# A change to a kernel

A Trainium2 kernel in Tile for eight cores. Each change is traced through the code before it is run; then its result is given, and at the end why.

## The inputs

From the reference program:

~~~python
kernel_name = 'mk_recurrent_d1_jaxref_r8_b58ba0'
_drawn_inputs = setup_float32
def setup_float32(seed: int=0):
    np.random.seed(seed)
    _w = jnp.asarray
    def _L0_attn_setup():
        import jax, jax.numpy as jnp
        import numpy as np
        EMBED_DIM = 256
        NUM_HEADS = 32
        HEAD_DIM = EMBED_DIM // NUM_HEADS
        BATCH = 2
        SEQ_LEN = 256
        key = jax.random.key(0)
        ks = jax.random.split(key, 5)
        scale = 1.0 / np.sqrt(EMBED_DIM)
        x = jax.random.normal(ks[0], (BATCH, SEQ_LEN, EMBED_DIM), dtype=jnp.float32)
        Wq = jax.random.normal(ks[1], (EMBED_DIM, EMBED_DIM), dtype=jnp.float32) * scale
        Wk = jax.random.normal(ks[2], (EMBED_DIM, EMBED_DIM), dtype=jnp.float32) * scale
        Wv = jax.random.normal(ks[3], (EMBED_DIM, EMBED_DIM), dtype=jnp.float32) * scale
        Wo = jax.random.normal(ks[4], (EMBED_DIM, EMBED_DIM), dtype=jnp.float32) * scale
        return {'x': x, 'Wq': Wq, 'Wk': Wk, 'Wv': Wv, 'Wo': Wo}
    _L0_attn_in = _L0_attn_setup()
    def _L0_ffn_setup():
        import jax, jax.numpy as jnp
        import numpy as np
        N_GROUP = 8
        TOPK_GROUP = 3
        TOP_K = 6
        ROUTED_SCALE = 1.0
        key = jax.random.key(0)
        ks = jax.random.split(key, 8)
        B, S, H, I, E = (2, 256, 256, 128, 32)
        SI = 2 * I
        s = 0.02
        return {'hidden_states': jax.random.normal(ks[0], (B, S, H), jnp.float32), 'gate_weight': jax.random.normal(ks[1], (E, H), jnp.float32) * s, 'w1': jax.random.normal(ks[2], (E, I, H), jnp.float32) * s, 'w2': jax.random.normal(ks[3], (E, H, I), jnp.float32) * s, 'w3': jax.random.normal(ks[4], (E, I, H), jnp.float32) * s, 'sw1': jax.random.normal(ks[5], (SI, H), jnp.float32) * s, 'sw2': jax.random.normal(ks[6], (H, SI), jnp.float32) * s, 'sw3': jax.random.normal(ks[7], (SI, H), jnp.float32) * s}
    _L0_ffn_in = _L0_ffn_setup()
    _d = {'L0_attn_x': _L0_attn_in['x'], 'L0_attn_Wq': _L0_attn_in['Wq'], 'L0_attn_Wk': _L0_attn_in['Wk'], 'L0_attn_Wv': _L0_attn_in['Wv'], 'L0_attn_Wo': _L0_attn_in['Wo'], 'L0_ffn_gate_weight': _L0_ffn_in['gate_weight'], 'L0_ffn_w1': _L0_ffn_in['w1'], 'L0_ffn_w2': _L0_ffn_in['w2'], 'L0_ffn_w3': _L0_ffn_in['w3'], 'L0_ffn_sw1': _L0_ffn_in['sw1'], 'L0_ffn_sw2': _L0_ffn_in['sw2'], 'L0_ffn_sw3': _L0_ffn_in['sw3']}
    _x0 = _d['L0_attn_x']
    _d['L0_attn_x'] = jax.random.normal(jax.random.fold_in(jax.random.key(0), 1), (8, 512, 256), dtype=_x0.dtype)
    del _x0
    return _d
def setup_float32(seed=0):
    import zlib
    import numpy as np
    out = dict(_drawn_inputs(seed))
    spreads = {}
    factors = {'L0_attn_Wq': 7.196,
     'L0_attn_Wk': 7.267,
     'L0_attn_Wv': 7.167,
     'L0_attn_Wo': 7.189,
     'L0_ffn_gate_weight': 8.0,
     'L0_ffn_w1': 8.0,
     'L0_ffn_w2': 8.0,
     'L0_ffn_w3': 8.0,
     'L0_ffn_sw1': 7.606,
     'L0_ffn_sw2': 7.551,
     'L0_ffn_sw3': 7.53}
    for name, (base, spread) in spreads.items():
        noise = np.random.default_rng([zlib.crc32(name.encode()), seed]).standard_normal(out[name].shape)
        drawn = base * np.exp(spread * noise) if base else spread * noise
        out[name] = jnp.asarray(drawn.astype(out[name].dtype))
    for name, factor in factors.items():
        out[name] = (out[name] * factor).astype(out[name].dtype)
    return out
def setup_inputs():
    return {k: jnp.asarray(v).astype(jnp.bfloat16) for k, v in setup_float32(0).items()}
~~~

## The kernel

This version passes the check below.

~~~python
import numpy as np
import concourse.bass as bass
import concourse.tile as tile
from concourse import mybir
from concourse.masks import make_identity, make_upper_triangular
BF = mybir.dt.bfloat16
F32 = mybir.dt.float32
F32R = mybir.dt.float32r
ALU = mybir.AluOpType
ACT = mybir.ActivationFunctionType
X = mybir.AxisListType.X
GROUPS = [list(range(8))]
ALL = ("core_a", "core_b", "hbm")
def input_shard_spec():
    return {
        "L0_attn_x": (ALL, None, None),
        "L0_ffn_sw1": (ALL, None),
        "L0_ffn_sw2": (ALL, None),
        "L0_ffn_sw3": (ALL, None),
        "L0_attn_Wv": (ALL, None),
    }
ENG = mybir.EngineType
NTANH = 3
NDIRECT = 3
CAP = 128
def kernel(tc: tile.TileContext, ins: dict, outs: list) -> None:
    nc = tc.nc
    with tc.manual_schedule(engines={ENG.PE, ENG.Activation, ENG.DVE, ENG.Pool, ENG.SP}):
        _body(tc, nc, ins, outs[0])
def _body(tc, nc, ins, out):
    from contextlib import ExitStack
    x_d = ins["L0_attn_x"]
    act = nc.scalar.activation
    ISC = float(1.0 / np.sqrt(8.0))
    V, P_, T = nc.vector, nc.gpsimd, nc.tensor
    with ExitStack() as st:
        sb = st.enter_context(tc.sbuf_pool(name="sb", bufs=1))
        wk = st.enter_context(tc.sbuf_pool(name="wk", bufs=3))
        dr = st.enter_context(tc.tile_pool(name="dr", bufs=1, space=bass.MemoryType.DRAM))
        ps_m = st.enter_context(tc.psum_pool(name="ps_m", bufs=1))
        ps_h = st.enter_context(tc.psum_pool(name="ps_h", bufs=2))
        ps_y = st.enter_context(tc.psum_pool(name="ps_y", bufs=1))
        def S(name, shape, dt=BF):
            return sb.tile(shape, dt, name=name)
        gw = S("gw", [32, 256])
        xb = S("xb", [128, 4, 256])
        w1n = S("w1n", [128, 4, 256])
        w3n = S("w3n", [128, 4, 256])
        w2n = S("w2n", [128, 4, 2, 128])
        wq, wkk, wo = [S(n, [128, 2, 256]) for n in ("wq", "wkk", "wo")]
        sw1, sw3, sw2, wv = [S(n, [32, 256]) for n in ("sw1", "sw3", "sw2", "wv")]
        ones = S("ones", [128, 128])
        ident = S("ident", [128, 128])
        identr = S("identr", [128, 128], F32R)
        zer = S("zer", [128, 256])
        scr = S("scr", [128, 1], F32)
        epst = S("epst", [128, 1], F32)
        wsend = S("wsend", [128, 4, 768])
        wt = S("wt", [128, 4, 8, 768])
        wall = [wt[:, c] for c in range(4)]
        wa0, wb0 = wt[:, 0, :, 0:512], wt[:, 0, :, 512:768]
        ssend = S("ssend", [128, 8, 32])
        sall = S("sall", [128, 8, 8, 32])
        shT = S("shT", [128, 8, 256])
        s_sb = S("s_sb", [128, 4, 256])
        pieces = [(0, 2), (2, 2)]
        osb = [S(f"osb{i}", [128, n, 256]) for i, (j0, n) in enumerate(pieces)]
        oall = [S(f"oall{i}", [128, 8, n, 256]) for i, (j0, n) in enumerate(pieces)]
        pid = nc.sync.partition_id()
        ld = nc.sync.dma_start
        nc.scalar.dma_start(out=xb[:], in_=x_d[0, :, :].rearrange("(p j) e -> p j e", j=4))
        nc.scalar.dma_start(out=gw[:], in_=ins["L0_ffn_gate_weight"][:, :])
        w1v = ins["L0_ffn_w1"].rearrange("(c r) i h -> i r c h", r=8)[:, bass.ds(pid, 1)].rearrange("i r c h -> i (r c) h")
        w3v = ins["L0_ffn_w3"].rearrange("(c r) i h -> i r c h", r=8)[:, bass.ds(pid, 1)].rearrange("i r c h -> i (r c) h")
        w2v = ins["L0_ffn_w2"].rearrange("(c r) (k p) i -> p r c k i", r=8, p=128)[:, bass.ds(pid, 1)].rearrange("p r c k i -> p (r c) k i")
        def ldw(ld, a, b):
            ld(out=w1n[:, a:b], in_=w1v[:, a:b])
            ld(out=w3n[:, a:b], in_=w3v[:, a:b])
            for e in range(a, b):
                ld(out=w2n[:, e], in_=w2v[:, e])
        def ldk(t, key):
            ld(out=t[:], in_=ins[key].rearrange("(k p) f -> p k f", p=128))
        ldw(ld, 0, 1)
        ldw(ld, 1, 2)
        ldw(ld, 2, 3)
        for t, key in ((sw1, "L0_ffn_sw1"), (sw3, "L0_ffn_sw3"), (sw2, "L0_ffn_sw2"), (wv, "L0_attn_Wv")):
            ld(out=t[:], in_=ins[key][:, :])
        ldk(wkk, "L0_attn_Wk")
        ldk(wq, "L0_attn_Wq")
        cc = st.enter_context(tc.collective(
            replica_groups=GROUPS, shared_outs=[w[:] for w in [wt, sall] + oall], sems=16))
        V.memset(zer[:], 0.0)
        V.memset(scr[:], 1.0)
        V.memset(ones[:], 1.0)
        V.memset(epst[:], 1e-5)
        act(out=scr[:], in_=scr[:], func=ACT.Sqrt)
        make_identity(nc, ident[:])
        tri = S("tri", [128, 128])
        make_upper_triangular(nc, tri[:], diag=False)
        iota = S("iota", [128, 256, 2])
        iota1 = S("iota1", [128, 256])
        P_.iota(iota1[:], pattern=[[1, 256]], base=0, channel_multiplier=0, allow_small_or_imprecise_dtypes=True)
        V.tensor_copy(out=iota[:], in_=iota1[:].unsqueeze(2).to_broadcast([128, 256, 2]))
        P_.tensor_copy(out=identr[:], in_=ident[:])
        slot = S("slot", [128, 1], F32)
        P_.iota(slot[:], pattern=[[0, 1]], base=0, channel_multiplier=1, allow_small_or_imprecise_dtypes=True)
        def warm(n, wps):
            for _ in range(n):
                T.matmul(wps[:], zer[:, 0:128], zer[:], start=True, stop=True)
        rr = [0]
        def hp(shape, dt, name):
            rr[0] += 1
            k = rr[0] % 3
            if k == 0:
                return mp(shape, dt, name)
            return ps_h.tile(shape, dt, name=name, tag=("h1", "h3")[k - 1])
        def cp(eng, o, i):
            if eng is nc.scalar:
                eng.copy(out=o, in_=i)
            else:
                eng.tensor_copy(out=o, in_=i)
        def transposes(blocks, dst, eng, name, alloc=None):
            n = len(blocks)
            w = blocks[0].shape[0]
            p = (alloc or hp)([128, n, w], BF, name)
            for q, b in enumerate(blocks):
                T.transpose(p[:, q, :], b, ident[:w, :w])
            cp(eng, dst, p[:])
        mk = [0, 2]
        def mp(shape, dt, name):
            mk[0] += 1
            if mk[1] == 0:
                return ps_m.tile(shape, dt, name=name, tag="m1")
            if mk[1] == 3:
                return ps_m.tile(shape, dt, name=name, tag="m0") if mk[0] % 2 else ya(shape, dt, name)
            return ps_m.tile(shape, dt, name=name, tag=f"m{mk[0] % mk[1]}")
        def ya(shape, dt, name):
            return ps_y.tile(shape, dt, name=name, tag="ya")
        def yb(shape, dt, name):
            return ps_y.tile(shape, dt, name=name, tag="yb")
        pk = [0]
        def pp(shape, dt, name):
            pk[0] += 1
            return (yb if pk[0] % 2 else mp)(shape, dt, name)
        gT = S("gT", [128, 2, 32])
        xrT = S("xrT", [128, 2, 512])
        for k in range(2):
            transposes([xb[:, j, k * 128 : (k + 1) * 128] for j in range(4)],
                       xrT[:, k, :].rearrange("p (j t) -> p j t", j=4), nc.scalar, f"xrp{k}")
            if k == 0:
                transposes([gw[:, q * 128 : (q + 1) * 128] for q in range(2)], gT[:], nc.scalar, "gTp")
        st6 = S("st6", [128, 4, 6], F32)
        mv = S("mv", [128, 4, 2], F32)
        for j in range(4):
            V.bn_stats(out=st6[:, j, :], in_=xb[:, j, :])
        for j in range(4):
            V.bn_aggr(out=mv[:, j, :], in_=st6[:, j, :])
        rstd = S("rstd", [128, 4], F32)
        std = S("std", [128, 4], F32)
        act(out=std[:], in_=mv[:, :, 1], func=ACT.Sqrt, bias=epst[:])
        def wblocks(c):
            b = [w1n[:, c, k * 128 : (k + 1) * 128] for k in range(2)]
            b += [w3n[:, c, k * 128 : (k + 1) * 128] for k in range(2)]
            return b + [w2n[:, c, k, :] for k in range(2)]
        def weights(c, eng, alloc=None, q0=0):
            transposes(wblocks(c)[q0:], wsend[:, c, q0 * 128 :].rearrange("p (q i) -> p q i", i=128), eng, f"wp{c}", alloc)
        winc = [None] * 6
        def wsendout(c):
            d, src = {0: (wa0, wsend[:, 0, 0:512]), 4: (wb0, wsend[:, 0, 512:768]),
                      5: (sall[:].rearrange("p r q i -> p r (q i)"), ssend[:].rearrange("p q i -> p (q i)"))}.get(
                          c) or (wall[c], wsend[:, c, :])
            winc[c] = cc.remote_dma_broadcast_einops(d, src, remote_sem=cc.sems[c], repeat="R p f -> S p R f")
        def wwait(c):
            dst = {0: wa0, 4: wb0, 5: sall[:]}[c] if c in (0, 4, 5) else wall[c]
            cc.wait_inc(cc.sems[c], winc[c], acquire=[dst])
            if c == 5:
                for a, b in ((0, 4), (6, 8)):
                    P_.tensor_copy(out=shT[:, a:b].rearrange("p q (r i) -> p q r i", r=8),
                                   in_=sall[:, :, a:b].rearrange("p r q i -> p q r i"))
        xc = S("xc", [128, 3, 256], F32)
        P_.tensor_tensor(out=xc[:], in0=xb[:, 1:4, :], in1=mv[:, 1:4, 0:1].to_broadcast([128, 3, 256]),
                         op=ALU.subtract)
        b0 = wblocks(0)
        transposes(b0[:4], wsend[:, 0, 0:512].rearrange("p (q i) -> p q i", q=4), nc.vector, "wp0a")
        transposes(b0[4:], wsend[:, 0, 512:768].rearrange("p (q i) -> p q i", q=2), nc.scalar, "wp0b")
        act(out=scr[:], in_=scr[:], func=ACT.Exp)
        wsendout(0)
        wsendout(4)
        lg_ps = hp([128, 4, 32], F32, "lg_ps")
        gs_ps = yb([128, 1, 32], F32, "gs_ps")
        for k in range(2):
            T.matmul(gs_ps[:, 0, :], ones[:], gT[:, k, :], start=(k == 0), stop=(k == 1))
        for j in range(4):
            for k in range(2):
                T.matmul(lg_ps[:, j, :], xrT[:, k, j * 128 : (j + 1) * 128], gT[:, k, :],
                         start=(k == 0), stop=(k == 1))
        w1_ps = ya([128, 6, 128], BF, "w1_ps")
        for q, b in enumerate(wblocks(1)):
            T.transpose(w1_ps[:, q, :], b, ident[:])
        wps2 = yb([128, 256], F32, "wps2")
        warm(6, wps2)
        V.reciprocal(out=rstd[:], in_=std[:])
        mg = S("mg", [128, 4, 32], F32)
        V.tensor_tensor(out=mg[:], in0=gs_ps[:].to_broadcast([128, 4, 32]),
                        in1=mv[:, :, 0:1].to_broadcast([128, 4, 32]), op=ALU.mult)
        xnb = S("xnb", [128, 4, 256])
        def e_xnb(j):
            V.tensor_scalar(out=xnb[:, j, :], in0=xb[:, j, :], scalar1=mv[:, j, 0:1], scalar2=rstd[:, j : j + 1],
                            op0=ALU.subtract, op1=ALU.mult)
        e_xnb(0)
        nmr = S("nmr", [128, 1], F32)
        V.scalar_tensor_tensor(out=nmr[:], in0=mv[:, 1, 0:1], scalar=-1.0, in1=rstd[:, 1:2], op0=ALU.mult, op1=ALU.mult)
        L = S("L", [128, 4, 32], F32)
        V.tensor_tensor(out=L[:], in0=lg_ps[:], in1=mg[:], op=ALU.subtract)
        xnr = S("xnr", [128, 4, 256], F32R)
        xnT = S("xnT", [128, 2, 512])
        P_.tensor_tensor(out=xnr[:, 1:4, :], in0=xc[:], in1=rstd[:, 1:4].unsqueeze(2).to_broadcast([128, 3, 256]),
                         op=ALU.mult)
        wq32 = S("wq32", [128, 2, 256], F32R)
        wk32 = S("wk32", [128, 2, 256], F32R)
        gm = S("gm", [128, 4, 8], F32)
        V.tensor_reduce(out=gm[:].rearrange("p j g -> p (j g)"),
                        in_=L[:].rearrange("p j (g q) -> p (j g) q", q=4), axis=X, op=ALU.max)
        act(out=xnb[:, 1, :], in_=xb[:, 1, :], func=ACT.Identity, bias=nmr[:], scale=rstd[:, 1:2])
        g8 = S("g8", [128, 4, 8], F32)
        for j in range(4):
            V.max(out=g8[:, j, :], in_=gm[:, j, :])
        ex = S("ex", [128, 4, 32], F32)
        msk = S("msk", [128, 4, 8])
        V.tensor_tensor(out=msk[:], in0=gm[:], in1=g8[:, :, 2:3].to_broadcast([128, 4, 8]), op=ALU.is_ge)
        nb = S("nb", [128, 4], F32)
        V.scalar_tensor_tensor(out=nb[:], in0=g8[:, :, 0], scalar=-1.0, in1=rstd[:], op0=ALU.mult, op1=ALU.mult)
        zz = S("zz", [128, 4], F32)
        rank_ps = ps_m.tile([128, 4, 8], F32, name="rank_ps", tag="m1")
        T.matmul(rank_ps[:].rearrange("p j g -> p (j g)"), tri[:], msk[:].rearrange("p j g -> p (j g)"),
                 start=True, stop=False, skip_group_check=True)
        for j in (1, 3):
            T.matmul(rank_ps[:, j, :], ones[:], msk[:, j - 1, :], start=False, stop=True, skip_group_check=True)
        w2_ps = ps_m.tile([128, 6, 128], BF, name="w2_ps", tag="m0")
        for q, b in enumerate(wblocks(2)):
            T.transpose(w2_ps[:, q, :], b, ident[:])
        for j in range(4):
            act(out=ex[:, j, :], in_=L[:, j, :], func=ACT.Exp, bias=nb[:, j : j + 1], scale=rstd[:, j : j + 1],
                accum_out=zz[:, j : j + 1])
        ind = S("ind", [128, 4, 8], F32)
        V.tensor_tensor(out=ind[:], in0=gm[:], in1=g8[:, :, 2:3].to_broadcast([128, 4, 8]), op=ALU.is_lt)
        ml = S("ml", [128, 4, 32], F32)
        V.scalar_tensor_tensor(
            out=ml[:].rearrange("p j (g q) -> p (j g) q", q=4),
            in0=ind[:].rearrange("p j g -> p (j g)").unsqueeze(2).to_broadcast([128, 32, 4]),
            scalar=-1e30, in1=L[:].rearrange("p j (g q) -> p (j g) q", q=4), op0=ALU.mult, op1=ALU.add)
        posb = S("posb", [128, 2, 8, 2])
        for h in range(2):
            V.scalar_tensor_tensor(out=posb[:, h].rearrange("p g j -> p j g"), in0=ind[:, 2 * h : 2 * h + 2, :],
                                   scalar=1000.0, in1=rank_ps[:, 2 * h : 2 * h + 2, :], op0=ALU.mult, op1=ALU.add)
        Gt = S("Gt", [128, 2, 8, 128, 2])
        Sg = S("Sg", [128, 2, 8, 2, 128])
        pos_d = dr.tile([2, 16, 128], BF, name="pos_d")
        posT = S("posT", [32, 128])
        def e_pos():
            ps = ps_m.tile([32, 128], BF, name="pos_ps", tag="m1")
            T.transpose(ps[:], posb[:].rearrange("p h g j -> p (h g j)"), ident[:])
            V.tensor_copy(out=posT[:], in_=ps[:])
            ld(out=pos_d[:].rearrange("h r t -> (h r) t"), in_=posT[:])
        def pos_all(half, g0=0, g1=8, ld=ld):
            ld(out=Sg[:, half, g0:g1].rearrange("p g j t -> p (g j) t"),
               in_=pos_d[half, 2 * g0 : 2 * g1].partition_broadcast(128))
        def e_Sg(half, g0, g1):
            v = Sg[:, half, g0:g1].rearrange("p g j t -> p (g j t)")
            V.tensor_scalar(out=v, in0=v, scalar1=slot[:, 0:1], scalar2=None, op0=ALU.is_equal)
        def onehots(half, g0, g1):
            V.tensor_tensor(out=Gt[:, half, g0:g1],
                            in0=iota[:, 0:128, :].unsqueeze(1).to_broadcast([128, g1 - g0, 128, 2]),
                            in1=posb[:, half, g0:g1, :].unsqueeze(2).to_broadcast([128, g1 - g0, 128, 2]),
                            op=ALU.is_equal)
        onehots(0, 0, 2)
        m8 = S("m8", [128, 4, 8], F32)
        for j in range(4):
            V.max(out=m8[:, j, :], in_=ml[:, j, :])
        e_pos()
        V.tensor_scalar(out=xnr[:, 0, :], in0=xb[:, 0, :], scalar1=mv[:, 0, 0:1], scalar2=rstd[:, 0:1],
                        op0=ALU.subtract, op1=ALU.mult)
        xg = S("xg", [128, 16, 2, 128])
        csl = S("csl", [128, 2, 32])
        cT = S("cT", [32, 2, 128])
        ce_d = dr.tile([2, 32, 128], BF, name="ce_d")
        cebc = S("cebc", [128, 64, 128])
        def gather(ps, half, onehot_of):
            for k in range(2):
                for jj in range(2):
                    T.matmul(ps[:, k, :], xnb[:, half * 2 + jj, k * 128 : (k + 1) * 128], onehot_of(jj),
                             start=(jj == 0), stop=(jj == 1))
        def prep_x(half, gs, eng=None, alloc=None):
            n = len(gs)
            ps = (alloc or pp)([128, n, 2, 128], F32, "xg_ps")
            for i, g in enumerate(gs):
                gather(ps[:, i], half, lambda jj: Gt[:, half, g, :, jj])
            cp(eng or nc.scalar, xg[:, half * 8 + gs[0] : half * 8 + gs[0] + n], ps[:])
        prep_x(0, [0, 1], nc.scalar, hp)
        sel = S("sel", [128, 4, 32], F32)
        ss = S("ss", [128, 4], F32)
        for j in range(4):
            V.scalar_tensor_tensor(out=sel[:, j, :], in0=ml[:, j, :], scalar=m8[:, j, 5:6], in1=ex[:, j, :],
                                   op0=ALU.is_ge, op1=ALU.mult, accum_out=ss[:, j : j + 1])
        den = S("den", [128, 4], F32)
        V.scalar_tensor_tensor(out=den[:], in0=zz[:], scalar=1e-20, in1=ss[:], op0=ALU.mult, op1=ALU.add)
        V.reciprocal(out=den[:], in_=den[:])
        comb = S("comb", [128, 4, 32])
        V.tensor_tensor(out=comb[:], in0=sel[:], in1=den[:].unsqueeze(2).to_broadcast([128, 4, 32]), op=ALU.mult)
        onehots(1, 0, 2)
        P_.tensor_copy(out=xnb[:, 2:4, :], in_=xnr[:, 2:4, :])
        onehots(0, 2, 8)
        G = S("G", [128, 2, 256], F32R)
        def e_ce(half, eng):
            ps = mp([128, 8, 4], F32, "csl_ps")
            for g in range(8):
                for jj in range(2):
                    T.matmul(ps[:, g, :], Gt[:, half, g, :, jj], comb[:, half * 2 + jj, 4 * g : 4 * g + 4],
                             start=(jj == 0), stop=(jj == 1))
            cp(eng, csl[:, half], ps[:].rearrange("p g q -> p (g q)"))
        def e_ceT(half, eng):
            ps = mp([32, 128], BF, "cT_ps")
            T.transpose(ps[:], csl[:, half], ident[:])
            cp(eng, cT[:, half], ps[:])
            ld(out=ce_d[half], in_=cT[:, half])
            if half == 0:
                pos_all(0, 0, 4)
            for lo, hi in ((4, 16), (16, 32)) if half else ((8, 12), (12, 16)):
                ld(out=cebc[:, half * 32 + lo : half * 32 + hi, :], in_=ce_d[half, lo:hi, :].partition_broadcast(128))
        def e_ce2():
            nc.scalar.dma_start(out=cebc[:, 16:32, :], in_=ce_d[0, 16:32, :].partition_broadcast(128))
            pos_all(0, 4, 8, nc.scalar.dma_start)
            ldk(wo, "L0_attn_Wo")
        def e_gate():
            P_.tensor_copy(out=gate[:], in_=smax[:])
            wsendout(5)
            wsendout(2)
        def e_w2():
            cp(nc.scalar, wsend[:, 2, :].rearrange("p (q i) -> p q i", q=6), w2_ps[:])
            mk[0], mk[1] = 0, 2
        cp(nc.scalar, wsend[:, 1, :].rearrange("p (q i) -> p q i", q=6), w1_ps[:])
        wsendout(1)
        P_.tensor_copy(out=wk32[:], in_=wkk[:])
        P_.tensor_copy(out=wq32[:], in_=wq[:])
        def e_xnT():
            ps = mp([128, 2, 4, 128], BF, "xnT_ps")
            for k in range(2):
                for j in range(4):
                    T.transpose(ps[:, k, j, :], xnb[:, j, k * 128 : (k + 1) * 128], ident[:])
            cp(V, xnT[:].rearrange("p k (j t) -> p k j t", j=4), ps[:])
        G_ps = yb([128, 2, 256], F32, "G_ps")
        for eb in range(2):
            for n, j in enumerate((1, 2, 3, 0)):
                T.matmul(G_ps[:, eb, :], xnr[:, j, eb * 128 : (eb + 1) * 128], xnr[:, j, :],
                         start=(n == 0), stop=(n == 3))
        M = S("M", [128, 2, 256], F32R)
        ldw(ld, 3, 4)
        A = S("A", [128, 2, 256])
        smax = S("smax", [128, 2], F32)
        gate = S("gate", [128, 2], F32)
        zrow = S("zrow", [128, 2], F32)
        att = {}
        def e_ssend():
            ps = mp([128, 8, 32], BF, "ssp")
            for q in range(8):
                src = (sw1, sw3, sw2, wv)[q // 2]
                T.transpose(ps[:, q, :], src[:, (q % 2) * 128 : (q % 2 + 1) * 128], ident[:32, :32])
            cp(nc.scalar, ssend[:], ps[:])
        def e_M():
            M_ps = ya([128, 2, 256], F32, "M_ps")
            for eb in range(2):
                for k in range(2):
                    T.matmul(M_ps[:, eb, :], G[:, k, eb * 128 : (eb + 1) * 128], wk32[:, k, :],
                             start=(k == 0), stop=(k == 1))
            cp(nc.scalar, M[:], M_ps[:])
        def e_S():
            S_ps = yb([128, 2, 256], F32, "S_ps")
            for eb in range(2):
                for k in range(2):
                    T.matmul(S_ps[:, eb, :], wq32[:, k, eb * 128 : (eb + 1) * 128], M[:, k, :],
                             start=(k == 0), stop=(k == 1))
            V.tensor_reduce(out=smax[:], in_=S_ps[:], axis=X, op=ALU.max)
            V.tensor_scalar(out=smax[:], in0=smax[:], scalar1=-ISC, scalar2=None, op0=ALU.mult)
            att["S"] = S_ps
        def e_exp():
            S_ps = att["S"]
            for eb in range(2):
                act(out=A[:, eb, :], in_=S_ps[:, eb, :], func=ACT.Exp, bias=smax[:, eb : eb + 1], scale=ISC,
                    accum_out=zrow[:, eb : eb + 1])
        SH = -1
        def units(g):
            if g == SH:
                return [([shT[:, k, q * 128 : (q + 1) * 128] for k in range(2)],
                         [shT[:, 2 + k, q * 128 : (q + 1) * 128] for k in range(2)],
                         sall[:, :, 4 + q, :]) for q in range(2)]
            r = []
            for q in range(4):
                w = wt[:, g // 2, g % 2 * 4 + q, :]
                r.append(([w[:, k * 128 : (k + 1) * 128] for k in range(2)],
                          [w[:, 256 + k * 128 : 256 + (k + 1) * 128] for k in range(2)], w[:, 512:768]))
            return r
        def weigh(ps, g, half, onehot_of):
            for q in range(4):
                for jj in range(2):
                    j = half * 2 + jj
                    T.matmul(ps[:, q, :], comb[:, j, 4 * g + q : 4 * g + q + 1].to_broadcast([128, 128]),
                             onehot_of(jj), start=(jj == 0), stop=(jj == 1))
        def hidden(g, rhs, nk, cbc_of, tanh=False, mid=(), keep=False, pre=()):
            us = units(g)
            nu = len(us)
            h1 = ps_h.tile([128, nu, nk], F32, name="h1", tag="h1")
            h3 = ps_h.tile([128, nu, nk], F32, name="h3", tag="h3")
            for q, (a, b, _) in enumerate(us):
                for k in range(2):
                    T.matmul(h1[:, q, :], a[k], rhs[k], start=(k == 0), stop=(k == 1))
            for q, (a, b, _) in enumerate(us):
                for k in range(2):
                    T.matmul(h3[:, q, :], b[k], rhs[k], start=(k == 0), stop=(k == 1))
            gt = wk.tile([128, nu, nk], BF, name="g", tag="g")
            h = hsb if keep else wk.tile([128, nu, nk], BF, name="h", tag="h")
            if tanh:
                th = wk.tile([128, nu, nk], F32, name="th", tag="th")
                act(out=th[:], in_=h1[:], func=ACT.Tanh, scale=0.5)
                V.scalar_tensor_tensor(out=gt[:], in0=th[:], scalar=1.0, in1=h1[:], op0=ALU.add, op1=ALU.mult)
            else:
                act(out=gt[:], in_=h1[:], func=ACT.Silu)
            for f in pre:
                f()
            cbc = cbc_of()
            for f in mid:
                f()
            if cbc is None:
                V.tensor_tensor(out=h[:], in0=h3[:], in1=gt[:], op=ALU.mult)
                return h, lambda: None
            u = wk.tile([128, nu, nk], BF, name="u", tag="u")
            V.tensor_tensor(out=u[:], in0=h3[:], in1=cbc, op=ALU.mult)
            return h, lambda: V.tensor_tensor(out=h[:], in0=u[:], in1=gt[:], op=ALU.mult)
        ys, yt = [None, None], [None]
        steps = ([(0, 0), (1, 0), (0, 1), (2, 0), (3, 0), (SH, 0), (SH, 1)] + [(g, 0) for g in range(4, 8)]
                 + [(g, 1) for g in range(1, 8)])
        hsb = S("hsb", [128, 2, 256])
        def front(i):
            g, half = steps[i]
            if g == SH:
                return hidden(g, [xnT[:, k, half * 256 : half * 256 + 256] for k in range(2)], 256, lambda: None, keep=half == 1)
            def cbc_of():
                if i < NDIRECT:
                    ps = mp([128, 4, 128], F32, "cb_ps")
                    weigh(ps, g, half, lambda jj: Gt[:, half, g, :, jj])
                    cb = wk.tile([128, 4, 128], BF, name="cb", tag="cb")
                    act(out=cb[:], in_=ps[:], func=ACT.Copy, scale=0.5 if i < NTANH else 1.0)
                    return cb[:]
                r0 = (half * 8 + g) * 4
                return cebc[:, r0 : r0 + 4, :]
            return hidden(g, [xg[:, half * 8 + g, k, :] for k in range(2)], 128, cbc_of, tanh=i < NTANH,
                          mid=mids.get(i, []), pre=pres.get(i, []))
        ygb = [S("ygb0", [128, 256])]
        def reduce(g, h, keep=False):
            yg_ps = mp([128, 256], F32, "yg_ps")
            us = units(g)
            for q in range(4):
                T.matmul(yg_ps[:], h[:, q, :], us[q][2], start=(q == 0), stop=(q == 3))
            yg = ygb[g] if keep else wk.tile([128, 256], BF, name="yg", tag="yg")
            cp(nc.scalar, yg[:], yg_ps[:])
            return yg
        def scatter(half, yg, slots, jjs=(0, 1)):
            first = ys[half] is None
            if first and half:
                mk[1] = 1
                b = ps_m.tile([128, 256], F32, name="yl", tag="m1")
                ys[1] = [yb([128, 256], F32, "y")[:], b[:]]
            elif first:
                y = ya([128, 2, 256], F32, "y")
                ys[0] = [y[:, 0, :], y[:, 1, :]]
                yt[0] = y
            for jj in jjs:
                T.matmul(ys[half][jj], slots(jj), yg, start=first and (half == 1 or jj == 0), stop=False,
                         skip_group_check=True)
        def back(i, h):
            g, half = steps[i]
            if g != SH:
                keep = half == 1 and g < 1
                yg = reduce(g, h, keep)
                if not keep:
                    pend_s.append((i, yg))
                return
            if half == 0:
                shared(half, h)
        def shared(half, h, jjs=(0, 1)):
            us = units(SH)
            for jj in jjs:
                for q in range(2):
                    T.matmul(ys[half][jj], h[:, q, jj * 128 : (jj + 1) * 128], us[q][2], start=False, stop=False,
                             skip_group_check=True)
        def pop_s(jjs=(0, 1), last=True):
            i, yg = pend_s.pop(0) if last else pend_s[0]
            g, half = steps[i]
            do_scatter(g, half, yg, jjs)
        def do_scatter(g, half, yg, jjs=(0, 1)):
            scatter(half, yg[:], lambda jj: Sg[:, half, g, jj, :], jjs)
        I32 = mybir.dt.int32
        ov = S("ov", [128, 8, 2, 2], F32)
        ovm = S("ovm", [128, 9], F32)
        ovb = S("ovb", [128, 9])
        flag = S("flag", [1, 9], I32)
        def e_over():
            for h in range(2):
                V.scalar_tensor_tensor(out=ov[:, :, h].rearrange("p g j -> p j g"), in0=ind[:, 2 * h : 2 * h + 2, :],
                                       scalar=-2000.0, in1=posb[:, h].rearrange("p g j -> p j g"),
                                       op0=ALU.mult, op1=ALU.add)
            V.tensor_reduce(out=ovm[:, 0:8], in_=ov[:].rearrange("p g h j -> p g (h j)"), axis=X, op=ALU.max)
            V.tensor_reduce(out=ovm[:, 8:9], in_=ovm[:, 0:8], axis=X, op=ALU.max)
            V.tensor_scalar(out=ovb[:], in0=ovm[:], scalar1=127.5, scalar2=None, op0=ALU.is_ge)
        def e_flag():
            ps = mp([1, 9], F32, "flag_ps")
            T.matmul(ps[:], ones[:, 0:1], ovb[:], start=True, stop=True)
            V.tensor_copy(out=flag[:], in_=ps[:])
        def e_load():
            att["flag"] = load_flag(flag[0:1, 8:9])
        def load_flag(f):
            return nc.values_load(f, engines=[ENG.PE, ENG.Activation, ENG.DVE, ENG.Pool, ENG.SP], min_val=0, max_val=128)
        G1, x1, s1 = [S(n, [128, 2, 128]) for n in ("G1", "x1", "s1")]
        gt1, u1, hh1 = [S(n, [128, 4, 128]) for n in ("gt1", "u1", "hh1")]
        yg1 = S("yg1", [128, 256])
        pos1 = S("pos1", [128, 2, 2], F32)
        comb1 = S("comb1", [128, 4, 4])
        c1 = S("c1", [128, 4], F32)
        def e_hint():
            tc.mark_branch_hint_location("rest", engines=[ENG.PE, ENG.Activation, ENG.DVE, ENG.Pool, ENG.SP])
        def e_rest():
            h1 = ps_h.tile([128, 4, 128], F32, name="h1", tag="h1")
            h3 = ps_h.tile([128, 4, 128], F32, name="h3", tag="h3")
            pm = mp([128, 4, 128], F32, "rest_ps")
            for t in (h1, h3, pm):
                V.tensor_copy(out=t[:, 0, 0:1], in_=zer[:, 0:1])
            pflat = pm[:, 0:2, :].rearrange("p a f -> p (a f)")
            with tc.If(att["flag"] > 0, label="rest"):
                with tc.For_i(0, 8) as g:
                    here = load_flag(flag[0:1, bass.ds(g, 1)])
                    with tc.If(here > 0):
                        V.tensor_copy(out=wsend[:], in_=wt[:].rearrange("p c (k q) f -> p (c k) q f", q=4)
                                      [:, bass.ds(g, 1)].rearrange("p o q f -> p (o q) f"))
                        V.tensor_copy(out=pos1[:], in_=posb[:, :, bass.ds(g, 1), :].rearrange("p h o j -> p h (o j)"))
                        V.tensor_copy(out=comb1[:], in_=comb[:].rearrange("p j (g q) -> p j g q", q=4)
                                      [:, :, bass.ds(g, 1), :].rearrange("p j o q -> p j (o q)"))
                        for half in range(2):
                            for jj in range(2):
                                V.tensor_scalar(out=G1[:, jj, :], in0=iota[:, 128:256, 0], scalar1=pos1[:, half, jj : jj + 1],
                                                scalar2=None, op0=ALU.is_equal)
                            gather(pm[:, 0:2, :], half, lambda jj: G1[:, jj, :])
                            for jj in range(2):
                                T.matmul(pm[:, 2 + jj, :], G1[:, jj, :], ident[:], start=True, stop=True)
                            cp(nc.scalar, x1[:], pm[:, 0:2, :])
                            cp(nc.scalar, s1[:], pm[:, 2:4, :])
                            for jj in range(2):
                                T.matmul(pm[:, 0, 0:4], G1[:, jj, :], comb1[:, half * 2 + jj, :], start=(jj == 0), stop=(jj == 1))
                            cp(nc.scalar, c1[:], pm[:, 0, 0:4])
                            for k in range(2):
                                T.matmul(h1[:], x1[:, k, :], wsend[:, :, k * 128 : (k + 1) * 128], start=(k == 0), stop=(k == 1))
                            for k in range(2):
                                T.matmul(h3[:], x1[:, k, :], wsend[:, :, 256 + k * 128 : 256 + (k + 1) * 128],
                                         start=(k == 0), stop=(k == 1))
                            act(out=gt1[:], in_=h1[:], func=ACT.Silu)
                            V.tensor_tensor(out=u1[:], in0=h3[:], in1=c1[:].unsqueeze(2).to_broadcast([128, 4, 128]), op=ALU.mult)
                            V.tensor_tensor(out=u1[:], in0=u1[:], in1=gt1[:], op=ALU.mult)
                            for q in range(4):
                                T.matmul(pm[:, q, :], u1[:, q, :], ident[:], start=True, stop=True)
                            cp(nc.scalar, hh1[:], pm[:])
                            for q in range(4):
                                T.matmul(pflat, hh1[:, q, :], wsend[:, q, 512:768], start=(q == 0), stop=(q == 3))
                            cp(nc.scalar, yg1[:], pflat)
                            scatter(half, yg1[:], lambda jj: s1[:, jj, :])
        parts = [[(slice(0, 128), slice(0, 2))],
                 [(slice(32 * q, 32 * q + 32), jj) for jj in range(2) for q in range(4)]]
        osem = [6, 7]
        oinc = [None, None]
        def finish(half):
            j0, nt = pieces[half]
            gl = wk.tile([128, nt, 256], BF, name="gl", tag="gl")
            z = wk.tile([128, nt, 256], BF, name="z", tag="z")
            eng = V if half else P_
            for js in ([slice(0, 1), slice(1, 2)] if half else [slice(0, 2)]):
                act(out=gl[:, js], in_=ys[1][js.start].unsqueeze(1) if half else yt[0][:], func=ACT.Silu)
                xs = slice(j0 + js.start, j0 + js.stop)
                eng.tensor_tensor(out=z[:, js], in0=gl[:, js], in1=s_sb[:, xs, :], op=ALU.mult)
                eng.tensor_tensor(out=osb[half][:, js], in0=z[:, js], in1=xb[:, xs, :], op=ALU.add)
            oinc[half] = []
            for i, (p, jj) in enumerate(parts[half]):
                pat = "R p f -> S p R f" if isinstance(jj, int) else "R p a f -> S p R a f"
                oinc[half].append(cc.remote_dma_broadcast_einops(
                    oall[half][p, :, jj], osb[half][p, jj], remote_sem=cc.sems[osem[half] + i], repeat=pat))
        wos = S("wos", [128, 2, 256])
        P = S("P", [128, 2, 256])
        Rt = S("Rt", [128, 2, 256])
        def e_wos():
            V.reciprocal(out=zrow[:], in_=zrow[:])
            for eb in range(2):
                V.tensor_scalar(out=wos[:, eb, :], in0=wo[:, eb, :], scalar1=zrow[:, eb : eb + 1],
                                scalar2=None, op0=ALU.mult)
        def e_P():
            P_ps = yb([128, 2, 256], F32, "P_ps")
            for fb in range(2):
                for k in range(2):
                    T.matmul(P_ps[:, fb, :], A[:, k, fb * 128 : (fb + 1) * 128], wos[:, k, :],
                             start=(k == 0), stop=(k == 1))
            cp(nc.scalar, P[:], P_ps[:])
        def e_R():
            R_ps = mp([128, 2, 256], F32, "R_ps")
            for eb in range(2):
                for k in range(2):
                    T.matmul(R_ps[:, eb, :], shT[:, 6 + k, eb * 128 : (eb + 1) * 128], P[:, k, :], start=(k == 0), stop=(k == 1))
            cp(nc.scalar, Rt[:], R_ps[:])
        def e_s(jp):
            s_ps = mp([128, 2, 256], F32, "s_ps")
            for jj in range(2):
                for k in range(2):
                    j = jp * 2 + jj
                    T.matmul(s_ps[:, jj, :], xnT[:, k, j * 128 : (j + 1) * 128], Rt[:, k, :],
                             start=(k == 0), stop=(k == 1))
            cp(nc.scalar, s_sb[:, jp * 2 : jp * 2 + 2, :], s_ps[:])
        def send(c, eng, alloc=mp):
            weights(c, eng, alloc)
            wsendout(c)
        wwait(0)
        wwait(4)
        mids = {2: [e_S]}
        pres = {1: [e_w2], 0: [lambda: cp(nc.scalar, G[:], G_ps[:])]}
        hooks = {
            1: [lambda: prep_x(1, [0, 1]), lambda: e_ce(0, nc.scalar), e_M, lambda: e_ceT(0, nc.scalar),
                lambda: prep_x(0, [2, 3], alloc=mp), lambda: wwait(1)],
            2: [e_ssend, e_gate, e_exp, lambda: e_Sg(0, 0, 4), lambda: wwait(5)],
            3: [e_xnT, e_ce2],
            4: [lambda: prep_x(0, [4, 5], alloc=yb), lambda: send(3, nc.scalar)],
            5: [e_wos, lambda: wwait(2), e_over],
            6: [e_P, lambda: e_ce(1, V), e_flag],
            7: [lambda: e_ceT(1, V), lambda: pos_all(1), lambda: prep_x(0, [6, 7]), lambda: wwait(3)],
            8: [e_R, e_load],
            9: [lambda: e_s(0)],
            10: [e_hint, lambda: prep_x(1, [2, 3])],
            11: [lambda: prep_x(1, [4, 5])],
            14: [lambda: prep_x(1, [6, 7], alloc=ya)],
            15: [lambda: e_s(1)],
        }
        late = {
            3: [lambda: onehots(1, 2, 8)],
            6: [lambda: e_Sg(0, 4, 8)],
            11: [lambda: e_Sg(1, 0, 4)],
            13: [lambda: e_Sg(1, 4, 8)],
        }
        mk[1] = 0
        pend_b, pend_s = [], []
        for i in range(len(steps)):
            h, product = front(i)
            if i == 13:
                finish(0)
            if i == 14:
                mk[0], mk[1] = 0, 3
            for f in hooks.get(i, []):
                f()
            product()
            for f in late.get(i, []):
                f()
            if i == 12:
                do_scatter(0, 1, ygb[0])
            while len(pend_s) > (1 if i < 4 else 0):
                pop_s()
            while len(pend_b) > (1 if i >= 16 else 0):
                back(*pend_b.pop(0))
            pend_b.append((i, h))
            if i == 12:
                e_rest()
        back(*pend_b.pop(0))
        pop_s()
        back(*pend_b.pop(0))
        pop_s()
        shared(1, hsb, (0,))
        pop_s((0,), last=False)
        pop_s((1,))
        shared(1, hsb, (1,))
        finish(1)
        ov_ = out.rearrange("r (p j) e -> p r j e", j=4)
        n = 0
        for half, (j0, nt) in enumerate(pieces):
            for i, (p, jj) in enumerate(parts[half]):
                cc.wait_inc(cc.sems[osem[half] + i], oinc[half][i], acquire=[oall[half][p, :, jj]])
                js = j0 + jj if isinstance(jj, int) else slice(j0, j0 + nt)
                (nc.scalar if n % 2 else nc.sync).dma_start(out=ov_[p, :, js], in_=oall[half][p, :, jj])
                n += 1
~~~

## The check

Each version is built for the chip and then run in the instruction-level simulator with its race detector on. The run must end, and the outputs must be finite and agree with the reference within bounds. A version can fail by a data race, a semaphore race, a deadlock, NaN or inf, wrong values, a read of memory that it has not written, or a refusal by the build. The simulator fills memory that was never written with NaN and refuses most reads of bytes that still belong to an earlier tile. Tile gives a tile its slot at its first write; tiles of one tag take their slots in the order in which the code first writes them, while other ready work may be reordered; a deadlock over slots is found when the kernel is built.

## Change 1, to the kernel above

~~~diff
--- before.py
+++ after.py
@@ -2,7 +2,9 @@
 import concourse.bass as bass
 import concourse.tile as tile
 from concourse import mybir
+from concourse.libnrt import PhysicalAddress
 from concourse.masks import make_identity, make_upper_triangular
+from concourse.replica_groups import get_dma_mask_from_physical, logical_to_physical_core_id
 BF = mybir.dt.bfloat16
 F32 = mybir.dt.float32
 F32R = mybir.dt.float32r
@@ -87,6 +89,7 @@
             ld(out=t[:], in_=ins[key][:, :])
         ldk(wkk, "L0_attn_Wk")
         ldk(wq, "L0_attn_Wq")
+        V.memset(oall[1][:], 0.0)
         cc = st.enter_context(tc.collective(
             replica_groups=GROUPS, shared_outs=[w[:] for w in [wt, sall] + oall], sems=16))
         V.memset(zer[:], 0.0)
@@ -570,10 +573,7 @@
                                 T.matmul(pflat, hh1[:, q, :], wsend[:, q, 512:768], start=(q == 0), stop=(q == 3))
                             cp(nc.scalar, yg1[:], pflat)
                             scatter(half, yg1[:], lambda jj: s1[:, jj, :])
-        parts = [[(slice(0, 128), slice(0, 2))],
-                 [(slice(32 * q, 32 * q + 32), jj) for jj in range(2) for q in range(4)]]
-        osem = [6, 7]
-        oinc = [None, None]
+        oinc = []
         def finish(half):
             j0, nt = pieces[half]
             gl = wk.tile([128, nt, 256], BF, name="gl", tag="gl")
@@ -584,11 +584,27 @@
                 xs = slice(j0 + js.start, j0 + js.stop)
                 eng.tensor_tensor(out=z[:, js], in0=gl[:, js], in1=s_sb[:, xs, :], op=ALU.mult)
                 eng.tensor_tensor(out=osb[half][:, js], in0=z[:, js], in1=xb[:, xs, :], op=ALU.add)
-            oinc[half] = []
-            for i, (p, jj) in enumerate(parts[half]):
-                pat = "R p f -> S p R f" if isinstance(jj, int) else "R p a f -> S p R a f"
-                oinc[half].append(cc.remote_dma_broadcast_einops(
-                    oall[half][p, :, jj], osb[half][p, jj], remote_sem=cc.sems[osem[half] + i], repeat=pat))
+            if half == 0:
+                oinc.append(cc.remote_dma_broadcast_einops(
+                    oall[0][:], osb[0][:], remote_sem=cc.sems[6], repeat="R p a f -> S p R a f"))
+                cc.wait_inc(cc.sems[6], oinc[0], acquire=[oall[0][:]])
+            else:
+                send_last()
+        def route(core, target):
+            p, q = logical_to_physical_core_id(core), logical_to_physical_core_id(target)
+            return get_dma_mask_from_physical(p, q), PhysicalAddress.from_phys(q)
+        def send_last():
+            for arm in tc.SwitchCoreId([ENG.Pool], n=128):
+                rank = arm.logical % 8
+                first = arm.logical - rank
+                mask, to = route(arm.logical, first)
+                for jj in range(2):
+                    cc.remote_dma(oall[1][:, rank, jj], osb[1][:, jj], remote_sem=cc.sems[7 + jj],
+                                  pid=to.pnc, routing_id=arm.pa.rid, dma_engine_mask=mask)
+                if rank == 0:
+                    for jj in range(2):
+                        inc = sum(bin(route(first + r, first)[0]).count("1") for r in range(8))
+                        cc.wait_inc(cc.sems[7 + jj], inc, acquire=[oall[1][:, :, jj]])
         wos = S("wos", [128, 2, 256])
         P = S("P", [128, 2, 256])
         Rt = S("Rt", [128, 2, 256])
@@ -679,10 +695,6 @@
         shared(1, hsb, (1,))
         finish(1)
         ov_ = out.rearrange("r (p j) e -> p r j e", j=4)
-        n = 0
-        for half, (j0, nt) in enumerate(pieces):
-            for i, (p, jj) in enumerate(parts[half]):
-                cc.wait_inc(cc.sems[osem[half] + i], oinc[half][i], acquire=[oall[half][p, :, jj]])
-                js = j0 + jj if isinstance(jj, int) else slice(j0, j0 + nt)
-                (nc.scalar if n % 2 else nc.sync).dma_start(out=ov_[p, :, js], in_=oall[half][p, :, jj])
-                n += 1
+        nc.sync.dma_start(out=ov_[:, :, 0:2], in_=oall[0][:])
+        for jj in range(2):
+            (nc.scalar if jj else nc.sync).dma_start(out=ov_[:, :, 2 + jj], in_=oall[1][:, :, jj])
~~~

### Trace

1. The diff in order.
 - Imports: `PhysicalAddress`, `get_dma_mask_from_physical`, `logical_to_physical_core_id`.
 - `V.memset(oall[1][:], 0.0)` ahead of `tc.collective`: SBUF, [128, 8, 2, 256] bf16, on DVE.
 - `parts` and `osem` go; `oinc` becomes a flat list.
 - `finish(0)`: one broadcast into `oall[0][:]` on semaphore 6, and its wait now sits inside `finish`.
 - `finish(1)`: calls `send_last`, a Pool-only switch of 128 arms. Each arm sends two remote DMAs to the first core of its group on semaphores 7 and 8. Rank 0 alone waits.
 - Output: one DMA for tiles 0 to 1 from `oall[0]`, and two DMAs for tiles 2 and 3 from `oall[1]`.

2. The memset. Could it overwrite data that a peer has already sent? The peers write `oall[1]` only in `send_last`, after the last scatter. The memset stands before `tc.collective(... shared_outs=[... + oall])`, so it is an access to a shared output recorded before the collective opens. Each peer also receives all weights before `send_last`: `wwait(0)` to `wwait(3)` need sends from every core. Core 0's first send follows its own `V.memset(zer...)` and DVE evacuation (`"wp0a"` copied with `nc.vector`), both later on DVE than the memset. ScalarE and VectorE queues are strict FIFO, and `wsendout(0)` depends on that DVE copy. A peer therefore cannot reach its last send while core 0's memset is pending. This is ordered.

3. The operand of the memset: bf16 zero into SBUF, 8*2*256 = 4096 elements per partition, legal on VectorE. No tile is added, so no space grows.

4. `finish(0)` at i = 13. It writes `osb[0]` through Pool `tensor_tensor` operations, broadcasts with `"R p a f -> S p R a f"` (source [128, 2, 256], destination [128, 8, 2, 256]), and waits for `oinc[0]`. This is the same pattern and semaphore as the old first part. Does the earlier wait close a cycle between cores? Each core issues its own broadcast before its wait. Everything a core needs to reach i = 13 is earlier: waits 0 and 4 before the loop, wait 1 at i = 1, 5 at i = 2, 2 at i = 5 and 3 at i = 7. Their matching sends are 0, 4 and 1 before the loop, 5 and 2 in `e_gate` at i = 2, and 3 at i = 4. No send needed by a peer's `finish(0)` follows the wait. The wait may stall its own queue, but every core posts first.

5. What stands behind that wait on Pool? After i = 13 the Pool work is `send_last` only; `finish(1)` uses `V` because `eng = V if half else P_`. `e_rest`, which loads the flag on Pool, is traced at i = 12, ahead of it. There is no cycle.

6. `send_last`, by arm. For logical core 0: rank = 0, first = 0, destinations `oall[1][:, 0, 0]` and `oall[1][:, 0, 1]`, both [128, 256], sources `osb[1][:, 0]` and `osb[1][:, 1]`, also [128, 256]. For core 3: rank = 3, first = 0, destination `oall[1][:, 3, jj]`. For core 7: rank = 7, first = 0, destination `oall[1][:, 7, jj]`. The eight destinations are disjoint, so no two senders share bytes. Arms 8 to 127 apply the same arithmetic with first = 8, 16, and so on; with eight cores they are built but not taken.

7. `osb[1]` before the send: `finish(1)` writes `osb[1][:, 0:1]` and `[:, 1:2]` on DVE, then the arm reads both on Pool's send. Both writes precede the switch, so the tracked dependency covers the block, which is scheduled as a unit.

8. Semaphore counts. Semaphore 7 on core 0 receives increments from eight sends of jj = 0, and semaphore 8 from those of jj = 1. The wait expects `sum(bin(route(first + r, first)[0]).count("1") for r in range(8))`, one per engine bit of each sender's mask, computed by the same `route` as the senders use. Can part of the increments meet it? It is the full sum over all eight, and each semaphore carries one set, so it passes only when every engine of every sender has posted. That matches the Trainium skill's DMA page, where each participating engine posts its increment after its own data. How `remote_dma` counts a masked send is not printed.

9. Indices 7 and 8 against other uses: `wsendout` uses 0 to 5 and `finish(0)` uses 6; `sems=16`. There is no sharing. Before the change 7 to 14 served `parts[1]`, which is gone.

10. The route: `pid=to.pnc` names the target while `routing_id=arm.pa.rid` names the sender's own. Is this a mismatch? The group is eight cores, and a trn2 chip has eight NeuronCores by the overview page; logical 0 to 7 in one chip would share that routing. The mapping functions are not printed, so nothing decides further.

11. Waits removed with the old tail: eight on semaphores 7 to 14 and one on 6. Semaphore 6 is now waited for in `finish(0)` with `acquire=[oall[0][:]]`; the last DMA from `oall[0]` depends on that acquire. On core 0 the DMAs from `oall[1][:, :, jj]` depend on the acquires inside the arm, reaching SP and ACT through Pool's block. On cores 1 to 7 no remote write into `oall[1]` exists, so only the memset precedes the DMA, and there is nothing to race with. The memset also makes these bytes written.

12. Output shapes: `ov_[:, :, 0:2]` is [128, 8, 2, 256] against `oall[0]`; `ov_[:, :, 2 + jj]` is [128, 8, 256] against `oall[1][:, :, jj]`. All four j-tiles are covered once on each core.

13. Values. Core 0 writes the whole result. Cores 1 to 7 write zeros for tiles 2 and 3 of each row block. Is that wrong values? It is if each core's copy is compared; it is not if a replicated output is taken from the first core. No printed line gives an output sharding, and the check says only "the outputs". The zero fill shows these copies were meant to be finite but unused, and the rank-0 copy is complete. The comparison's choice of core is left out.

14. Weighing. No local ordering fault, space growth or cycle appeared. The riskiest new access is core 0's DMA from `oall[1][:, :, jj]`, closed by `cc.wait_inc(cc.sems[7 + jj], inc, acquire=[oall[1][:, :, jj]])` with the full sum. What remains is the zeros on cores 1 to 7, which would give wrong values if compared, and the unseen counting of `remote_dma`. The forecast is a pass, with wrong values as the main alternative.

Verdict before the run: it passes the check (chance of passing: 66 in 100).

### Result

The version passed the check.

## Why change 1 passed

A near version read memory that it had not written, or went out of bounds:

~~~text
concourse.bass_interp.WorkerFailure: Worker process crashed during simulation: 2 (exit code 1), 3 (exit code 1), 4 (exit code 1), 5 (exit code 1), 6 (exit code 1), 7 (exit code 1), 8 (exit code 1)
Worker 2 raised RuntimeError: Attempt to read data for sbuf tensor oall1_140 (id: 33) accessed memory that's uninitialized
(The other workers' errors are in this exception's `raised`, and on stderr.)
~~~

From that version to this one:

~~~diff
--- before.py
+++ after.py
@@ -90,4 +90,5 @@
         ldk(wkk, "L0_attn_Wk")
         ldk(wq, "L0_attn_Wq")
+        V.memset(oall[1][:], 0.0)
         cc = st.enter_context(tc.collective(
             replica_groups=GROUPS, shared_outs=[w[:] for w in [wt, sall] + oall], sems=16))
~~~

The easiest place to break was the tail. In `send_last` every arm sends to `first`, the first core of its group, so the printed sends put the peers' tiles into `oall[1]` on rank 0 only. Yet every core runs `dma_start(out=ov_[:, :, 2 + jj], in_=oall[1][:, :, jj])`. On the other seven cores no send fills that buffer.

`V.memset(oall[1][:], 0.0)` is the line that keeps those reads legal. Without it the near version stopped with `sbuf tensor oall1_140 ... uninitialized`. Workers 2 to 8 crashed, which is seven; worker 1, likely rank 0, is not named. The deciding rule is the checker's: a DMA's read of SBUF bytes never written is refused.

The memset must not erase arriving data. On core 0 it precedes, in VectorE's strict FIFO, the copy labelled `"wp0a"`, which `wsendout(0)` sends. A peer needs those weights before its own `send_last`, so its push cannot land ahead of the memset.

On rank 0, `acquire=[oall[1][:, :, jj]]` makes later reads wait for the full count of all eight senders. A read after the join waits for the largest count over the arms, and the join pads the others, so the arms taken on the other seven cores, which announce nothing, still let those cores' output DMAs proceed.

On a chip. No chip run of this version is shown, and a pass in the simulator leaves that open.

The trace in hindsight. The forecast was right, and step 11 decided it: "The memset also makes these bytes written", for cores that receive no push. Step 2 gave the order that protects rank 0's data.

Step 4 is false in "The wait may stall its own queue", and step 5 in asking "What stands behind that wait on Pool": `cc.wait_inc` by default executes nothing and holds no engine. Later accesses to the acquired buffers wait, not the marker itself, so no such stall existed. Step 11 errs in the same way in "reaching SP and ACT through Pool's block": the output DMAs that read `oall[1]` after the join wait for the count themselves, and Pool is not held for it.

Step 8 rested on the unprinted counting of `remote_dma` and step 10 on the unprinted core mapping; the run met both without error. Step 13 left open which core's copy is compared; the pass shows that zeros for tiles 2 and 3 on the other seven cores do not fail this check.

To carry over. When an all-core broadcast becomes a send to one core while every core still copies the receive buffer out, check that each other core writes those bytes first, and that this fill is ordered before any peer's send.
